# A change to a kernel

A Trainium2 kernel in raw Bass. Each change is traced through the code before it is run; then its result is given, and at the end why.

## The inputs

From the reference program:

~~~python
kernel_name = 'mk_decoder_preln_d1_seqx_r4_d7a339'
~~~

The reference program's inputs, by name, type and shape:

~~~text
x: float32 [8, 256, 512]
ctx_2048: float32 [8, 256, 512]
L0_attn_q_w: float32 [512, 512]
L0_attn_q_b: float32 [512]
L0_attn_k_w: float32 [512, 512]
L0_attn_k_b: float32 [512]
L0_attn_v_w: float32 [512, 512]
L0_attn_v_b: float32 [512]
L0_attn_o_w: float32 [512, 512]
L0_attn_o_b: float32 [512]
L0_xattn_ssm_kernel: float32 [32, 512]
L0_xattn_D: float32 [32]
L0_ffn_gate_weight: float32 [16, 512]
L0_ffn_expert_bias: float32 [16]
L0_ffn_gate_proj: float32 [16, 256, 512]
L0_ffn_up_proj: float32 [16, 256, 512]
L0_ffn_down_proj: float32 [16, 512, 256]
L0_ffn_shared_gate: float32 [256, 512]
L0_ffn_shared_up: float32 [256, 512]
L0_ffn_shared_down: float32 [512, 256]
~~~

## The kernel

This version passes the check below. Parts that the changes do not touch are left out, as marked.

~~~python
from contextlib import ExitStack
import numpy as np
import concourse.bass as bass
from concourse import mybir
F32 = mybir.dt.float32
F32R = mybir.dt.float32r
I32 = mybir.dt.int32
U32 = mybir.dt.uint32
ALU = mybir.AluOpType
ACT = mybir.ActivationFunctionType
AX_X = mybir.AxisListType.X
P = 128
B, S, D = 8, 256, 512
NT = B * S // P
TPB = S // P
DC = D // P
# ... lines 17 to 20 left out
NE, I_FF = 16, 256
IC = I_FF // P
TOPK = 4
SLOT_T = 2
SLOT = SLOT_T * P
NSLOT = B * S * TOPK // SLOT + NE - 1
NSLOT += NSLOT % 2
NROW = NSLOT * SLOT
NCOL = NROW // P
# ... lines 30 to 32 left out
KPAD = P - 1 + D
def decoder_program(nc, x, ctx2, qwT, kwT, vwT, owT, q_b, k_b, v_b, o_b, ssm, dskip, gateT, ebias,
                    gu_w, dn_w, c_ident, c_block, c_head, c_lt4, c_tri, c_free, c_slotk,
                    c_tok, out):
    with ExitStack() as ctx:
        def sb(name, shape, dt=F32):
            return ctx.enter_context(nc.sbuf_tensor(name, shape, dt))
        def sem(name):
            return ctx.enter_context(nc.semaphore(name))
        kpad_d = nc.dram_tensor("kpad_d", (CH, KPAD + 1), F32).ap()
        xs_d = nc.dram_tensor("xs_d", (B * S + P, D), F32).ap()
        PS = ctx.enter_context(nc.psum_tensor("PS", [P, 8, 512], F32))
        X = sb("X", [P, NT, D])
        ident = sb("ident", [P, P])
        nhalf = sb("nhalf", [P, TPB])
        Tz = [sb(f"Tz{k}", [P, D]) for k in range(2)]
        C2 = [sb(f"C2{k}", [P, DC * B, 2 * CD]) for k in range(2)]
        QY = sb("QY", [P, DC, B, S])
        wstage = QY[:].rearrange("p c b s -> p (c b s)").rearrange("p (w c n) -> p w c n", w=4, c=DC)
# ... lines 52 to 54 left out
        WH = sb1("WH", [P, 4, DC, D], F32R)
        WL = sb1("WL", [P, 4, DC, D], F32R)
        qb = sb1("qb", [P, DC])
        kb = sb1("kb", [P, D])
        vb = sb1("vb", [P, D])
        ob = sb1("ob", [P, D])
# ... lines 61 to 66 left out
        xn = [sb1(f"xn{i}", [P, TPB, D]) for i in range(2)]
        xTh = sb1("xTh", [P, DC, S], F32R)
        xTl = sb1("xTl", [P, DC, S], F32R)
        qE = sb1("qE", [P, DC, S])
# ... lines 71 to 119 left out
        def wait_apart(eng, semaphore, value):
            if eng.engine not in passed:
                passed[eng.engine] = sem(f"passed_{len(passed)}")
            eng.wait_ge(semaphore, value)
            eng.sem_inc(passed[eng.engine], 1)
# ... lines 125 to 129 left out
        def _(sp):
            sp.dma_start(ident[:], c_ident).then_inc(consts_in, 16)
# ... lines 132 to 149 left out
        def rstd(pool, ln, b):
            wait_apart(pool, mvs[ln], TPB * (b + 1))
            nc.gpsimd.tensor_scalar(ve[ln][:], mv[ln][:, :, 1], LN_EPS, None, ALU.add).then_inc(ves[ln], 1)
# ... lines 153 to 155 left out
        def _(pool):
# ... lines 157 to 168 left out
            nc.gpsimd.tensor_tensor(WL[:, 3], wstage[:, 3], WH[:, 3].bitcast(F32), ALU.subtract).then_inc(wo_lo, 1)
# ... lines 170 to 176 left out
        def _(act):
            def split_hi(i):
                act.wait_ge(w_in[i], 16)
                act.activation(WH[:, i], wstage[:, i], ACT.Copy).then_inc(w_hi, 1)
            def x_hi(b):
                for t in range(TPB):
                    act.wait_ge(trs[0], TPB * b + t + 1)
                    act.activation(xTh[:, :, t * P:(t + 1) * P], PS[:, 6 + t].rearrange("p (c n) -> p c n", c=DC),
                                   ACT.Copy).then_inc(xT_hi, 1)
# ... lines 186 to 197 left out
            def a_hi(b):
                for t in range(TPB):
                    act.wait_ge(aT_ps, TPB * b + t + 1)
                    act.activation(aTh[:, :, t * P:(t + 1) * P], PS[:, 6 + t].rearrange("p (c n) -> p c n", c=DC),
                                   ACT.Copy).then_inc(aT_hi, 1)
            def qy_evac(b):
                for t in range(TPB):
                    wait_apart(act, trs[1], TPB * b + t + 1)
                    act.activation(QY[:, :, b, t * P:(t + 1) * P], PS[:, 6 + t].rearrange("p (c n) -> p c n", c=DC),
                                   ACT.Copy).then_inc(qy_done, 1)
            def step(b, first=False, last=False):
                q_evac(b)
                k_evac(b)
                if not first:
                    a_hi(b - 1)
                if not last:
                    x_hi(b + 1)
                if not first:
                    qy_evac(b - 1)
# ... lines 217 to 229 left out
        def _(dve):
# ... lines 231 to 239 left out
            def ln_norm(ln, b):
                dve.wait_ge(rss[ln], b + 1)
                dve.wait_ge(trs[ln], TPB * b)
                for t in range(TPB):
                    dve.tensor_scalar(xn[ln][:, t], X[:, TPB * b + t], mv[ln][:, t, 0:1], rs[ln][:, t:t + 1],
                                      ALU.subtract, ALU.mult).then_inc(xns[ln], 1)
            def x_lo(b):
                for t in range(TPB):
                    dve.wait_ge(xT_hi, TPB * b + t + 1)
                    dve.tensor_tensor(xTl[:, :, t * P:(t + 1) * P], PS[:, 6 + t].rearrange("p (c n) -> p c n", c=DC),
                                      xTh[:, :, t * P:(t + 1) * P].bitcast(F32), ALU.subtract).then_inc(xT_lo, 1)
            def qp(b):
                dve.wait_ge(q_act, (DC + 1) * (b + 1))
                dve.tensor_tensor(qpT[:], qE[:], qR[:], ALU.add).then_inc(qp_done, 1)
            def k_bias(b):
                for t in range(TPB):
                    dve.wait_ge(k_ps, TPB * b + t + 1)
                    dve.tensor_tensor(kt[:, t], PS[:, t], kb[:], ALU.add).then_inc(kt_done, 1)
# ... lines 258 to 260 left out
            def k_phi(b):
                for t in range(TPB):
                    dve.wait_ge(k_act, TPB * b + t + 1)
                    dve.scalar_tensor_tensor(out=kp[:, t], in0=kt[:, t], scalar=0.0, in1=kE[:, t], op0=ALU.max,
                                             op1=ALU.add).then_inc(kp_done, 1)
            def v_bias(b):
                for t in range(TPB):
                    dve.wait_ge(v_ps, TPB * b + t + 1)
                    dve.tensor_tensor(v1[:, t, :, 0:P], PS[:, 2 + t].rearrange("p (c n) -> p c n", c=DC),
                                      vb[:].rearrange("p (c n) -> p c n", c=DC), ALU.add).then_inc(v_done, 1)
            def kv_mask(b):
                dve.wait_ge(kv_ps, b + 1)
                for h in range(2):
                    ps = PS[:, 4 + h, 0:2 * (P + 1)].rearrange("p (c n) -> p c n", c=2)
                    dve.tensor_tensor(KV[:, 2 * h:2 * h + 2], ps[:, :, 0:P],
                                      block[:].unsqueeze(1).broadcast_to([P, 2, P]), ALU.mult).then_inc(kv_done, 1)
                    dve.tensor_tensor(KS[:, 2 * h:2 * h + 2], ps[:, :, P:P + 1].broadcast_to([P, 2, HEADS]),
                                      headm[:, 2 * h:2 * h + 2], ALU.mult).then_inc(kv_done, 1)
            def att_norm(b):
                dve.wait_ge(att_ps, TPB * (b + 1))
                dve.tensor_scalar(dn[:], PS[:, 2, 0:TPB * HEADS], ATT_EPS, None, ALU.add).then_inc(dn_done, 1)
# ... lines 282 to 289 left out
            def a_lo(b):
                for t in range(TPB):
                    dve.wait_ge(aT_hi, TPB * b + t + 1)
                    dve.tensor_tensor(aTl[:, :, t * P:(t + 1) * P], PS[:, 6 + t].rearrange("p (c n) -> p c n", c=DC),
                                      aTh[:, :, t * P:(t + 1) * P].bitcast(F32), ALU.subtract).then_inc(aT_lo, 1)
            def x_add(b):
                for t in range(TPB):
                    dve.wait_ge(o_ps, TPB * b + t + 1)
                    dve.tensor_tensor(xo[:, t], PS[:, 6 + t], ob[:], ALU.add).then_inc(xo_done, 1)
                for t in range(TPB):
                    dve.wait_ge(xo_done, TPB * b + t + 1)
                    dve.tensor_tensor(X[:, TPB * b + t], X[:, TPB * b + t], xo[:, t], ALU.add).then_inc(x1_done, 1)
            def step(b, first=False, last=False):
                if not first:
                    att_norm(b - 1)
                if not last:
                    ln_stats(0, b + 1)
                qp(b)
                if not last:
                    ln_norm(0, b + 1)
                k_bias(b)
                if not first:
                    a_lo(b - 1)
                k_phi(b)
                v_bias(b)
                if not first:
                    x_add(b - 1)
                kv_mask(b)
                if not first:
                    ln_stats(1, b - 1)
                if not last:
                    x_lo(b + 1)
                if not first:
                    ln_norm(1, b - 1)
# ... lines 324 to 328 left out
            dve.tensor_tensor(kpad[:, P - 1:P], kpad[:, P - 1:P], dsk[:], ALU.add).then_inc(kpad_done, 1)
            for i in range(3):
                dve.wait_ge(w_hi, i + 1)
                dve.tensor_tensor(WL[:, i], wstage[:, i], WH[:, i].bitcast(F32), ALU.subtract).then_inc(w_lo, 1)
# ... lines 333 to 345 left out
        def _(pe):
# ... lines 347 to 405 left out
            def t2(b):
                pe.wait_ge(xns[1], TPB * (b + 1))
                pe.wait_ge(xo_done, TPB * (b + 1))
                pe.wait_ge(xT_lo, TPB * (b + 3) if not isinstance(b, int) else TPB * min(b + 3, B))
                transpose_tiles(xn[1], 6, trs[1])
            def step(b, first=False, last=False):
                qproj(b)
                pe.wait_ge(w_lo, 2)
                pe.wait_ge(at_done, TPB * b)
                token_proj(1, xTh, xTl, 0, k_ps)
                if not first:
                    att_t(b - 1)
                pe.wait_ge(w_lo, 3)
                token_proj(2, xTh, xTl, 2, v_ps)
                if not first:
                    pe.wait_ge(wo_lo, 1)
                    oproj(b - 1)
                kv(b)
                if not last:
                    t1(b + 1)
                att(b)
                if not first:
                    t2(b - 1)
# ... lines 429 to 449 left out
        zrow = sb("zrow", [P, D])
        gw_in, zero_done, zero_out = sem("gw_in"), sem("zero_done"), sem("zero_out")
# ... lines 452 to 471 left out
        QYh = QY[:].rearrange("p c b s -> p (c b) s")
        with nc.Block() as block_:
            @block_.sync
            def _(sp):
                load_expert(sp, NE, 1)
                sp.dma_start(gw[:], gateT.rearrange("(c p) n -> p c n", p=P)).then_inc(gw_in, 16)
                sp.wait_ge(zero_done, 1)
                sp.dma_start(xs_d[B * S:], zrow[:]).then_inc(zero_out, 16)
                sp.dma_start(out[B * S:], zrow[:]).then_inc(zero_out, 16)
                with sp.Fori(0, CH // 2 - 1) as i:
                    for k in range(2):
                        sp.wait_ge(conv_ps[k], DC * (i + 1))
                        load_head(sp, 2 * i + 2 + k, k)
            @block_.gpsimd
            def _(pool):
                def products(i, k):
# ... lines 488 to 492 left out
                    nc.gpsimd.tensor_tensor(o[:, :, 0:4 * CD].rearrange("p a (s j) -> p a s j", s=4),
                                            a[:, :, 0:CD].unsqueeze(2).broadcast_to([P, LB, 4, CD]), shifted,
                                            ALU.mult).then_inc(prod_done[k], 1)
                    nc.gpsimd.tensor_tensor(o[:, :, 4 * CD:], a[:, :, 0:4], a[:, :, 4:8], ALU.mult).then_inc(prod_done[k], 1)
                def half_term(i, k):
# ... lines 498 to 500 left out
                    nc.gpsimd.tensor_tensor(term[k][:, :, 7].rearrange("p a (t j) -> p a t j", t=2),
                                            Y[k][:, :, 4 * CD:].unsqueeze(2).broadcast_to([P, LB, 2, 4]),
                                            Q2[k][:, :, 4:12].rearrange("p a (t j) -> p a t j", t=2),
                                            ALU.mult).then_inc(term_pool[k], 1)
                nc.gpsimd.memset(zrow[:], 0.0).then_inc(zero_done, 1)
# ... lines 506 to 518 left out
            def _(act):
                act.wait_ge(gw_in, 16)
                act.activation(gwh[:], gw[:], ACT.Copy).then_inc(fixed_hi, 1)
                act.wait_ge(ws_in[1], 32)
                act.activation(wh[1][:], ws[1][:], ACT.Copy).then_inc(fixed_hi, 1)
                def pair_of_heads(i):
                    for k in range(2):
                        wait_apart(act, reduced[k], i)
                        act.activation(Q2[k][:].rearrange("p a (t j) -> p a t j", t=2),
                                       QYh[:, :, bass.ds((2 * i + k) * CD, CD)].unsqueeze(2).broadcast_to([P, LB, 2, CD]),
                                       ACT.Copy).then_inc(q2_done[k], 1)
                        for c in range(DC):
                            act.wait_ge(conv_ps[k], DC * i + c + 1)
                            act.activation(Y[k][:, c * B:(c + 1) * B].rearrange("p b n -> p (b n)"),
                                           PS[:, DC * k + c, 0:B * NPAIR], ACT.Copy).then_inc(y_done[k], 1)
# ... lines 534 to 537 left out
            def _(dve):
# ... lines 539 to 550 left out
                def reduce(i, k):
                    dve.wait_ge(term_dve[k], NM * (i + 1))
                    wait_apart(dve, term_pool[k], i + 1)
                    dve.tensor_reduce(QYh[:, :, bass.ds((2 * i + k) * CD, CD)],
                                      term[k][:].rearrange("p a s m -> p a m s"), AX_X, ALU.add).then_inc(reduced[k], 1)
                dve.wait_ge(fixed_hi, 1)
                dve.tensor_tensor(gwl[:], gw[:], gwh[:].bitcast(F32), ALU.subtract).then_inc(fixed_lo, 1)
                dve.wait_ge(fixed_hi, 2)
                dve.tensor_tensor(wl[1][:], ws[1][:], wh[1][:].bitcast(F32), ALU.subtract).then_inc(fixed_lo, 1)
                with dve.Fori(0, CH // 2) as i:
# ... lines 561 to 564 left out
            def _(pe):
# ... lines 566 to 575 left out
                with pe.Fori(1, CH // 2) as i:
                    pair_of_heads(i)
        st2.close()
        x3h = [sb(f"x3h{p}", [P, DC, P], F32R) for p in range(2)]
        x3l = [sb(f"x3l{p}", [P, DC, P], F32R) for p in range(2)]
        sg = [sb(f"sg{p}", [P, I_FF]) for p in range(2)]
        hh = [sb(f"hh{p}", [P, I_FF]) for p in range(2)]
# ... lines 583 to 588 stand in the diff
        ysl = [sb3(f"ysl{p}", [P, DC, P]) for p in range(2)]
        xn3 = [sb3(f"xn3{p}", [P, D]) for p in range(2)]
        bst3 = [sb3(f"bn_stat3{p}", [P, 6]) for p in range(2)]
        mv3 = [sb3(f"mean_var3{p}", [P, 2]) for p in range(2)]
        ve3 = [sb3(f"var_eps3{p}", [P, 1]) for p in range(2)]
        rs3 = [sb3(f"rstd3{p}", [P, 1]) for p in range(2)]
        def pair(name):
            return [sem(f"{name}{p}") for p in range(2)]
        ysl_done, t3_ps, x2_done, bn3, mv3s, ve3s, rs3s, xn3_done = (
            pair(n) for n in ("ysl_done", "t3_ps", "x2_done", "ln2_bn", "ln2_mv", "ln2_ve", "ln2_rstd", "ln2_xn"))
# ... lines 599 to 602 left out
        def split_psum(act, dve, ps, n, hi, lo, ready, hi_done, lo_done, bank, width):
            if act is not None:
                act.wait_ge(ready, n + 1)
                act.activation(hi[:], bank, ACT.Copy).then_inc(hi_done, 1)
            else:
                dve.wait_ge(hi_done, n + 1)
                dve.tensor_tensor(lo[:], bank, hi[:].bitcast(F32), ALU.subtract).then_inc(lo_done, 1)
        def three_pass(pe, out_, lh, ll, rh, rl, first, last):
            pe.matmul(out_, lh, rh, start=first, stop=False)
# ... lines 612 to 624 left out
        with nc.Block() as block_:
            @block_.sync
            def _(sp):
                with sp.Fori(0, B) as i:
                    for p in range(2):
                        sp.wait_ge(xn3_done[p], i + 1)
                        sp.dma_start(xs_d[bass.ds((TPB * i + p) * P, P)], xn3[p][:]).then_inc(xs_out[p], 16)
                for p in range(2):
                    sp.wait_ge(x3_done[p], B)
                sp.dma_start(out[0:B * S].rearrange("(t p) n -> p t n", p=P), X[:]).then_inc(x3_out, 16)
                sp.wait_ge(x3_out, 16)
                sp.wait_ge(zero_out, 32)
                for p in range(2):
# ... lines 638 to 661 stand in the diff
                def silu(i, p):
                    act.wait_ge(gu_ps[p], i + 1)
                    act.activation(sg[p][:], PS[:, 3 + p, 0:I_FF], ACT.Silu).then_inc(silu_done[p], 1)
                def hid_hi(i, p):
# ... lines 666 to 680 stand in the diff
                def x2(i, p):
                    dve.wait_ge(t3_ps[p], i + 1)
                    dve.tensor_tensor(X[:, TPB * i + p], X[:, TPB * i + p], PS[:, 0], ALU.add).then_inc(x2_done[p], 1)
                    wait_apart(dve, x2_done[p], i + 1)
                    dve.bn_stats(bst3[p][:], X[:, TPB * i + p]).then_inc(bn3[p], 1)
                    wait_apart(dve, bn3[p], i + 1)
                    dve.bn_aggr(mv3[p][:], bst3[p][:]).then_inc(mv3s[p], 1)
                def norm(i, p):
                    dve.wait_ge(xs_out[p], 16 * i)
                    dve.wait_ge(t4_ps[p], i)
                    dve.wait_ge(rs3s[p], i + 1)
                    dve.tensor_scalar(xn3[p][:], X[:, TPB * i + p], mv3[p][:, 0:1], rs3[p][:], ALU.subtract,
                                      ALU.mult).then_inc(xn3_done[p], 1)
                def x_lo(i, p):
                    dve.wait_ge(x3_hi[p], i + 1)
                    dve.tensor_tensor(x3l[p][:], bank_chunks(1), x3h[p][:].bitcast(F32), ALU.subtract).then_inc(x3_lo[p], 1)
# ... lines 697 to 702 left out
                def hid_lo(i, p):
                    dve.wait_ge(h_hi[p], i + 1)
                    dve.tensor_tensor(hTl[p][:], bank_chunks(5, IC), hTh[p][:].bitcast(F32), ALU.subtract).then_inc(h_lo[p], 1)
                def add_shared(i, p):
# ... lines 707 to 725 stand in the diff
                step(1, 1)
# ... lines 727 to 733 stand in the diff
            def _(pe):
                def t3(i, p, before):
                    pe.wait_ge(ysl_done[p], i + 1)
                    pe.wait_ge(x2_done[1 - p], before)
                    for c in range(DC):
                        mm = pe.transpose(PS[:, 0, c * P:(c + 1) * P], ysl[p][:, c], ident[:])
                    mm.then_inc(t3_ps[p], 1)
                def t4(i, p, before):
                    pe.wait_ge(xn3_done[p], i + 1)
                    pe.wait_ge(x3_lo[1 - p], before)
                    for c in range(DC):
                        mm = pe.transpose(PS[:, 1, c * P:(c + 1) * P], xn3[p][:, c * P:(c + 1) * P], ident[:])
                    mm.then_inc(t4_ps[p], 1)
# ... lines 747 to 751 left out
                def t5(i, p, before):
                    pe.wait_ge(h_done[p], i + 1)
                    pe.wait_ge(h_lo[1 - p], before)
                    for c in range(IC):
# ... lines 756 to 763 stand in the diff
                    router(i, p, i + p)
                    if not first:
# ... lines 766 to 775 stand in the diff
                step(1, 0)
                step(1, 1)
# ... lines 778 to 784 stand in the diff
                down(pe, 1, 1, dn_ps[1])
        st3.close()
        W4 = sb("W4", [P, NT, TOPK])
        IDX = sb("IDX", [P, NCOL], U32)
        WPOS = sb("WPOS", [P, NCOL])
        ES = sb("ES", [P, NSLOT], I32)
        st4 = ExitStack()
        def sb4(name, shape, dt=F32):
            return st4.enter_context(nc.sbuf_tensor(name, shape, dt))
        eb = sb4("eb", [P, NE])
        lt4 = sb4("lt4", [P, 4, 4])
        tri = sb4("tri", [P, P])
        free = sb4("free", [P, P])
        slotk = sb4("slotk", [P, B * S // SLOT])
        tok = sb4("tok", [P, NT + 1])
        ones = sb4("ones", [P, P])
        SC = sb4("SC", [P, NT, NE])
        BI = sb4("BI", [P, NT, NE])
        MB = sb4("MB", [P, NT, NE])
        g_hi, g_lo = sb4("g_hi", [P, NT * 4, 2]), sb4("g_lo", [P, NT * 4, 2])
        g_a, g_b, g_c, GS = (sb4(n, [P, NT * 4]) for n in ("g_a", "g_b", "g_c", "GS"))
        g_gt, g_eq = sb4("g_gt", [P, NT, 4, 4]), sb4("g_eq", [P, NT, 4, 4])
        V8 = sb4("V8", [P, NT, 8])
        I8 = sb4("I8", [P, NT, 8], U32)
        EF = sb4("EF", [P, NT, TOPK])
        OH = sb4("OH", [P, NT, TOPK, NE])
        OT = sb4("OT", [P, NT, TOPK, NE])
        WS = sb4("WS", [P, NT, TOPK])
        dsum, drec = sb4("dsum", [P, NT]), sb4("drec", [P, NT])
        SEL = sb4("SEL", [P, NT, NE])
        TOT = sb4("TOT", [P, NT, NE])
        acc = [sb4(f"acc{i}", [P, NT, NE]) for i in range(2)]
        NSK = sb4("NSK", [P, NE, B * S // SLOT])
        NS = sb4("NS", [P, NE])
        se = [sb4(f"se{i}", [P, NE]) for i in range(2)]
        base = sb4("base", [P, NE])
        POS = sb4("POS", [P, NT, NE])
        DEST = sb4("DEST", [P, NT, TOPK])
        DI, LOWI, HII = (sb4(n, [P, NT, TOPK], I32) for n in ("DI", "LOWI", "HII"))
        LOW, HIF, TOKV = (sb4(n, [P, NT, TOPK]) for n in ("LOW", "HIF", "TOKV"))
        SLE = sb4("SLE", [P, NSLOT, NE])
# ... lines 826 to 831 left out
        hot_used = [sem(f"hot_used{r}") for r in range(TOPK)]
        with nc.Block() as block_:
# ... lines 834 to 842 left out
            def _(pe):
# ... lines 844 to 849 left out
                def place(t, first=False, last=False):
                    for r in range(TOPK):
                        pe.wait_ge(hot_done, 3 * (TOPK * t + r + 1))
# ... lines 853 to 863 left out
            def _(dve):
                steps = [0]
                def link(ins):
                    steps[0] += 1
                    ins.then_inc(chain, 1)
                    dve.wait_ge(chain, steps[0])
                def tt(o, a, b, op):
                    link(dve.tensor_tensor(o, a, b, op))
# ... lines 872 to 910 left out
                dve.tensor_reduce(SEL[:], OH[:].rearrange("p t r e -> p t e r"), AX_X, ALU.add).then_inc(sel_done, 1)
# ... lines 912 to 921 left out
                while k < NT:
                    nxt = acc[n % 2]
                    link(dve.tensor_copy(nxt[:, 0:k], cur[:, 0:k]))
                    tt(nxt[:, k:], cur[:, k:], cur[:, 0:NT - k], ALU.add)
                    cur, k, n = nxt, 2 * k, n + 1
                tt(NSK[:], cur[:, NT - 1].unsqueeze(2).broadcast_to([P, NE, B * S // SLOT]),
                   slotk[:].unsqueeze(1).broadcast_to([P, NE, B * S // SLOT]), ALU.is_gt)
                reduce(NS[:], NSK[:])
                tt(POS[:], cur[:], TOT[:], ALU.subtract)
                cur, k, n = NS, 1, 0
                while k < NE:
                    nxt = se[n % 2]
                    link(dve.tensor_copy(nxt[:, 0:k], cur[:, 0:k]))
                    tt(nxt[:, k:], cur[:, k:], cur[:, 0:NE - k], ALU.add)
                    cur, k, n = nxt, 2 * k, n + 1
                ends = cur
                tt(base[:], ends[:], NS[:], ALU.subtract)
                link(dve.tensor_scalar(base[:], base[:], float(SLOT), None, ALU.mult))
                tt(SLE[:], ends[:].unsqueeze(1).broadcast_to([P, NSLOT, NE]),
                   free[:, 0:NSLOT].unsqueeze(2).broadcast_to([P, NSLOT, NE]), ALU.is_le)
                reduce(ESF[:], SLE[:])
                link(dve.tensor_scalar(ES[:], ESF[:], float(NE - 1), None, ALU.min))
                tt(POS[:], POS[:], base[:].unsqueeze(1).broadcast_to([P, NT, NE]), ALU.add)
                tt(POS[:].rearrange("p t e -> p (t e)"), POS[:].rearrange("p t e -> p (t e)"), PS[:, 0, 0:NT * NE], ALU.add)
                tt(OT[:], OH[:], POS[:].unsqueeze(2).broadcast_to([P, NT, TOPK, NE]), ALU.mult)
                reduce(DEST[:], OT[:])
                link(dve.tensor_copy(DI[:], DEST[:]))
                link(dve.tensor_scalar(LOWI[:], DI[:], P - 1, None, ALU.bitwise_and))
                link(dve.tensor_scalar(HII[:], DI[:], 7, None, ALU.arith_shift_right))
                link(dve.tensor_copy(LOW[:], LOWI[:]))
                link(dve.tensor_copy(HIF[:], HII[:]))
                tt(TOKV[:], tok[:, 0:NT].unsqueeze(2).broadcast_to([P, NT, TOPK]), LOW[:], ALU.subtract)
                def one_hots(t):
                    for r in range(TOPK):
                        dve.wait_ge(hot_used[r], t)
                        dve.tensor_scalar(lowhot[r][:], free[:], LOW[:, t, r:r + 1], None, ALU.is_equal).then_inc(hot_done, 1)
                        dve.tensor_scalar(colhot[r][:, 0], free[:, 0:NCOL], HIF[:, t, r:r + 1], TOKV[:, t, r:r + 1],
                                          ALU.is_equal, ALU.mult).then_inc(hot_done, 1)
                        dve.tensor_scalar(colhot[r][:, 1], free[:, 0:NCOL], HIF[:, t, r:r + 1], W4[:, t, r:r + 1],
                                          ALU.is_equal, ALU.mult).then_inc(hot_done, 1)
                one_hots(0)
                with dve.Fori(1, NT) as t:
                    one_hots(t)
                dve.wait_ge(hot_used[TOPK - 1], NT)
                link(dve.tensor_scalar(IDX[:], PS[:, 2, 0:NCOL], tok[:, NT:NT + 1], None, ALU.add))
                link(dve.tensor_copy(WPOS[:], PS[:, 2, NCOL:2 * NCOL]))
        st4.close()
        RING = 2 * SLOT_T
        NIT = NSLOT // 2
        idx = [sb(f"idx{q}", [P, 1], U32) for q in range(RING)]
        idy = [sb(f"idy{q}", [P, 1], U32) for q in range(RING)]
        xg = [sb(f"xg{q}", [P, D]) for q in range(RING)]
        yo = [sb(f"yo{q}", [P, D]) for q in range(RING)]
        def ring(name):
            return [sem(f"{name}{q}") for q in range(RING)]
        xg_in = ring("xg_in")
        idx_done, idy_done = sem("idx_done"), sem("idy_done")
        yo_done = sem("yo_done")
        def count(i, q):
            return B + 2 * i + q // 2
        add_out = sem("add_out")
        w5_hi, w5_lo, w5_lop, ws5_in = pair("w5_hi"), pair("w5_lo"), pair("w5_lop"), pair("ws5_in")
        HALVES = ((0, 3), (3, DC + IC))
        def next_slot(i, q):
            return i + (q + 2) // RING, (q // 2 + 1) % 2
        with nc.Block() as block_:
            @block_.sync
            def _(sp):
# ... lines 990 to 995 left out
                with sp.Fori(0, NIT - 1) as i:
# ... lines 997 to 1002 left out
            def _(pool):
                def ahead(i, q, n):
                    return i + (q + n) // RING, (q + n) % RING
                def gather(i, q):
                    nc.gpsimd.tensor_copy(idx[q][:], IDX[:, bass.ds(RING * i + q, 1)]).then_inc(idx_done, 1)
                    wait_apart(pool, idx_done, RING * i + q + 1)
                    nc.gpsimd.indirect_dma_start(out=xg[q][:], out_offset=None, in_=xs_d,
                                                 in_offset=bass.IndirectOffsetOnAxis(ap=idx[q][:, 0:1], axis=0)
                                                 ).then_inc(xg_in[q], 16)
                def scatter(i, q):
# ... lines 1013 to 1019 stand in the diff
                def w_lo_pool(i, w, half):
                    c = HALVES[half][1] - 1
                    pool.wait_ge(w5_hi[w], 2 * i + half + 1)
# ... lines 1023 to 1036 stand in the diff
                w_lo_pool(0, 0, 1)
                for q in range(RING):
                    step(0, q, first=True)
                with pool.Fori(1, NIT - 1) as i:
                    for q in range(RING):
                        step(i, q)
                for q in range(RING):
                    step(NIT - 1, q, last=True)
                scatter(NIT - 1, 2)
                scatter(NIT - 1, 3)
                pool.wait_ge(add_out, 16 * RING * NIT)
            @block_.scalar
            def _(act):
                def x_hi(i, q):
                    p, n = q % 2, count(i, q)
                    act.wait_ge(t4_ps[p], n + 1)
                    act.activation(x3h[p][:], bank_chunks(p), ACT.Copy).then_inc(x3_hi[p], 1)
                def silu(i, q):
                    p, n = q % 2, count(i, q)
                    act.wait_ge(gu_ps[p], n + 1)
                    act.activation(sg[p][:], PS[:, 3 + p, 0:I_FF], ACT.Silu).then_inc(silu_done[p], 1)
                def hid_hi(i, q):
                    p, n = q % 2, count(i, q)
                    act.wait_ge(t5_ps[p], n + 1)
                    act.activation(hTh[p][:], bank_chunks(5, IC), ACT.Copy).then_inc(h_hi[p], 1)
                def w_hi_part(i, w, half):
                    a, b = HALVES[half]
                    act.wait_ge(ws5_in[w], 32 * (i + 1))
                    act.activation(wh[w][:, a:b], ws[w][:, a:b], ACT.Copy).then_inc(w5_hi[w], 1)
                def step(i, q, last=False):
                    if not (last and q == RING - 1):
                        x_hi(i + (q + 1) // RING, (q + 1) % RING)
                    if not (last and q >= 2):
# ... lines 1070 to 1075 stand in the diff
                with act.Fori(0, NIT - 1) as i:
                    for q in range(RING):
                        step(i, q)
                for q in range(RING):
                    step(NIT - 1, q, last=True)
            @block_.vector
            def _(dve):
                def x_lo(i, q):
                    p, n = q % 2, count(i, q)
                    dve.wait_ge(x3_hi[p], n + 1)
                    dve.tensor_tensor(x3l[p][:], bank_chunks(p), x3h[p][:].bitcast(F32), ALU.subtract).then_inc(x3_lo[p], 1)
# ... lines 1087 to 1092 left out
                def hid_lo(i, q):
                    p, n = q % 2, count(i, q)
                    dve.wait_ge(h_hi[p], n + 1)
                    dve.tensor_tensor(hTl[p][:], bank_chunks(5, IC), hTh[p][:].bitcast(F32), ALU.subtract).then_inc(h_lo[p], 1)
                def y_out(i, q):
                    p, n = q % 2, count(i, q)
                    if not (isinstance(i, int) and i == 0):
                        dve.wait_ge(add_out, 16 * (RING * i + q - RING + 1))
                    dve.wait_ge(dn_ps[p], n + 1)
                    dve.tensor_copy(yo[q][:], PS[:, 6 + p]).then_inc(yo_done, 1)
                def w_lo_part(i, w, half):
                    a, b = HALVES[half]
                    dve.wait_ge(w5_hi[w], 2 * i + half + 1)
                    dve.tensor_tensor(wl[w][:, a:b - 1], ws[w][:, a:b - 1], wh[w][:, a:b - 1].bitcast(F32), ALU.subtract
                                      ).then_inc(w5_lo[w], 1)
                def step(i, q, first=False, last=False):
                    if not (last and q == RING - 1):
                        x_lo(i + (q + 1) // RING, (q + 1) % RING)
                    if not (last and q >= 2):
                        w_lo_part(*next_slot(i, q), q % 2)
                    hidden(i, q)
                    if not (first and q == 0):
                        y_out(*((i, q - 1) if q else (i - 1, RING - 1)))
                    hid_lo(i, q)
                w_lo_part(0, 0, 0)
                w_lo_part(0, 0, 1)
                x_lo(0, 0)
                for q in range(RING):
                    step(0, q, first=True)
                with dve.Fori(1, NIT - 1) as i:
                    for q in range(RING):
                        step(i, q)
                for q in range(RING):
                    step(NIT - 1, q, last=True)
# ... lines 1127 to 1157 left out
                def step(i, q, first=False, last=False):
                    if not (last and q == RING - 1):
                        t6(i + (q + 1) // RING, (q + 1) % RING)
                    gu5(i, q)
                    if not (first and q == 0):
                        down5(*((i, q - 1) if q else (i - 1, RING - 1)))
                    t7(i, q)
# ... lines 1165 to 1176 left out
def lay_out(x, ctx_2048, L0_attn_q_w, L0_attn_q_b, L0_attn_k_w, L0_attn_k_b, L0_attn_v_w, L0_attn_v_b,
# ... lines 1178 to 1180 left out
    f = np.ascontiguousarray
    c = np.asarray(ctx_2048).reshape(B, CH, CD, DC, P)[..., ::-1].transpose(1, 4, 3, 0, 2)
    c = np.concatenate([c, c], axis=-1)
    g = np.concatenate([np.asarray(L0_ffn_gate_proj), np.asarray(L0_ffn_shared_gate)[None]])
    u = np.concatenate([np.asarray(L0_ffn_up_proj), np.asarray(L0_ffn_shared_up)[None]])
    d = np.concatenate([np.asarray(L0_ffn_down_proj), np.asarray(L0_ffn_shared_down)[None]])
    gu = np.concatenate([g, u], axis=1).transpose(0, 2, 1).reshape(NE + 1, DC, P, 2 * I_FF).transpose(0, 2, 1, 3)
    dn = d.transpose(0, 2, 1).reshape(NE + 1, IC, P, D).transpose(0, 2, 1, 3)
    p = np.arange(P)
    e = np.arange(NE)
    vals = [
        f(x), f(c), f(np.asarray(L0_attn_q_w).T), f(np.asarray(L0_attn_k_w).T), f(np.asarray(L0_attn_v_w).T),
        f(np.asarray(L0_attn_o_w).T), f(np.asarray(L0_attn_q_b).reshape(DC, P).T), f(L0_attn_k_b), f(L0_attn_v_b), f(L0_attn_o_b),
        f(L0_xattn_ssm_kernel), f(np.asarray(L0_xattn_D)[:, None]), f(np.asarray(L0_ffn_gate_weight).T),
        f(L0_ffn_expert_bias), f(gu), f(dn),
        np.eye(P, dtype=np.float32),
        (p[:, None] // HD == p[None, :] // HD).astype(np.float32),
        ((np.arange(DC)[:, None] * GPD + p[:, None, None] // HD) == np.arange(HEADS)).astype(np.float32),
        np.broadcast_to((np.arange(4)[None, :] < np.arange(4)[:, None]).astype(np.float32), (P, 4, 4)).copy(),
        (p[:, None] < p[None, :]).astype(np.float32),
        np.broadcast_to(p.astype(np.float32), (P, P)).copy(),
        np.broadcast_to(np.arange(B * S // SLOT, dtype=np.float32) * SLOT, (P, B * S // SLOT)).copy(),
        np.concatenate([np.arange(NT)[None, :] * P + p[:, None] - B * S, B * S + p[:, None]], axis=1).astype(np.float32),
    ]
    return dict(zip(_NAMES, vals))
def kernel(**inputs):
    import concourse.bacc as _bacc
    from concourse import mybir as _mybir
    from concourse.bass_utils import run_bass_kernel_spmd as _run
    nc = _bacc.Bacc("TRN2", target_bir_lowering=False, num_devices=1)
    arrays, args = {}, []
    for name, a in lay_out(**inputs).items():
        arrays[f"in_{name}"] = a
        args.append(nc.dram_tensor(f"in_{name}", a.shape, _mybir.dt.from_np(a.dtype), kind="ExternalInput").ap())
    out = nc.dram_tensor("out_y", (B * S + P, D), F32, kind="ExternalOutput").ap()
    decoder_program(nc, *args, out)
    r = _run(nc, [arrays], core_ids=[0])
    return r.results[0]["out_y"][:B * S].reshape(B, S, D)
~~~

## The check

Each version is built for the chip and then run in the instruction-level simulator with its race detector on. The run must end, and the outputs must be finite and agree with the reference within bounds. A version can fail by a data race, a semaphore race, a deadlock, NaN or inf, wrong values, a read of memory that it has not written, or a refusal by the build. The simulator fills memory that was never written with NaN and refuses most reads of bytes that still belong to an earlier tile. The race detector takes semaphore waits and drains, with what follows from them, as order. Queue order serves between TensorE's matmuls and transposes, except in the row-tile case below; on another engine it does not order a compute instruction's write after an earlier compute instruction's read, whatever the distance. It also counts as data races, when nothing orders them, two engines on one PSUM bank and 32-partition quadrant, reads included; two matmuls from different row tiles of one tiling mode into one bank and quadrant; and two Pool instructions in which different Q7 cores both read or both write the same 16 partitions, the cores being counted from each operand's start partition. A wait on an engine's compute instruction covers its earlier compute instructions. Most reads of SBUF or PSUM bytes last written under another tensor's name are refused, padding included.

## Change 1, to the kernel above

~~~diff
--- before.py
+++ after.py
@@ -583,6 +583,7 @@
         hTh = [sb(f"hTh{p}", [P, IC, P], F32R) for p in range(2)]
         hTl = [sb(f"hTl{p}", [P, IC, P], F32R) for p in range(2)]
         LG = sb("LG", [P, NT, NE])
+        table_row = sb("table_row", [P, 1])
         st3 = ExitStack()
         def sb3(name, shape, dt=F32):
             return st3.enter_context(nc.sbuf_tensor(name, shape, dt))
@@ -638,24 +639,20 @@
                     sp.wait_ge(xs_out[p], 16 * B)
             @block_.gpsimd
             def _(pool):
-                def stage_y(i, p):
-                    wait_apart(pool, t3_ps[p], i)
-                    nc.gpsimd.tensor_copy(ysl[p][:], QY[:, :, i, p * P:(p + 1) * P]).then_inc(ysl_done[p], 1)
                 def rstd3(i, p):
                     wait_apart(pool, mv3s[p], i + 1)
                     nc.gpsimd.tensor_scalar(ve3[p][:], mv3[p][:, 1:2], LN_EPS, None, ALU.add).then_inc(ve3s[p], 1)
                     pool.wait_ge(ve3s[p], i + 1)
                     nc.gpsimd.tensor_tensor(rs3[p][:], ve3[p][:], nhalf[:, 0:1], ALU.pow).then_inc(rs3s[p], 1)
-                stage_y(0, 0)
-                stage_y(0, 1)
-                with pool.Fori(0, B - 1) as i:
+                with pool.Fori(0, B) as i:
                     for p in range(2):
                         rstd3(i, p)
-                        stage_y(i + 1, p)
-                for p in range(2):
-                    rstd3(B - 1, p)
             @block_.scalar
             def _(act):
+                def stage_y(i, p, first=False):
+                    if not first:
+                        wait_apart(act, t3_ps[p], i)
+                    act.activation(ysl[p][:], QY[:, :, i, p * P:(p + 1) * P], ACT.Copy).then_inc(ysl_done[p], 1)
                 def x_hi(i, p):
                     act.wait_ge(t4_ps[p], i + 1)
                     act.activation(x3h[p][:], bank_chunks(1), ACT.Copy).then_inc(x3_hi[p], 1)
@@ -666,15 +663,23 @@
                     act.wait_ge(t5_ps[p], i + 1)
                     act.activation(hTh[p][:], bank_chunks(5, IC), ACT.Copy).then_inc(h_hi[p], 1)
                 def step(i, p, last=False):
+                    if not last or p == 0:
+                        x_hi(i + p, 1 - p)
                     silu(i, p)
-                    if not last:
-                        x_hi(i + p, 1 - p)
+                    if not last and not (p == 1 and isinstance(i, int) and i == B - 2):
+                        stage_y(i + 1 + p, 1 - p)
                     hid_hi(i, p)
+                act.activation(table_row[:], ident[:, 0:1], ACT.Silu)
+                stage_y(0, 0, first=True)
+                stage_y(0, 1, first=True)
+                stage_y(1, 0)
                 x_hi(0, 0)
-                with act.Fori(0, B - 1) as i:
+                with act.Fori(0, B - 2) as i:
                     for p in range(2):
                         step(i, p)
-                step(B - 1, 0)
+                step(B - 2, 0)
+                step(B - 2, 1)
+                step(B - 1, 0, last=True)
                 step(B - 1, 1, last=True)
             @block_.vector
             def _(dve):
@@ -707,19 +712,22 @@
                     dve.wait_ge(dn_ps[p], i + 1)
                     dve.tensor_tensor(X[:, TPB * i + p], X[:, TPB * i + p], PS[:, 6 + p], ALU.add).then_inc(x3_done[p], 1)
                 def step(i, p, first=False, last=False):
+                    if not last or p == 0:
+                        x_lo(i + p, 1 - p)
                     if not last:
-                        x2(i + p, 1 - p)
-                        norm(i + p, 1 - p)
+                        x2(i + 1, p)
                     hidden(i, p)
+                    if not last:
+                        norm(i + 1, p)
                     logits(i, p)
                     if not first:
                         add_shared(i + p - 1, 1 - p)
-                    if not last:
-                        x_lo(i + p, 1 - p)
                     hid_lo(i, p)
                 x2(0, 0)
                 norm(0, 0)
+                x2(0, 1)
                 x_lo(0, 0)
+                norm(0, 1)
                 step(0, 0, first=True)
                 step(0, 1)
                 step(1, 0)
@@ -727,7 +735,7 @@
                 with dve.Fori(2, B - 1) as i:
                     for p in range(2):
                         step(i, p)
-                step(B - 1, 0)
+                step(B - 1, 0, last=True)
                 step(B - 1, 1, last=True)
                 add_shared(B - 1, 1)
             @block_.tensor
@@ -756,8 +764,10 @@
                         mm = pe.transpose(PS[:, 5, c * P:(c + 1) * P], hh[p][:, c * P:(c + 1) * P], ident[:])
                     mm.then_inc(t5_ps[p], 1)
                 def step(i, p, first=False, last=False):
+                    if not last or p == 0:
+                        t4(i + p, 1 - p, i + 1)
                     if not last:
-                        t3(i + p, 1 - p, i + 1)
+                        t3(i + 1, p, i + p + 1)
                     pe.wait_ge(x3_lo[p], i + 1)
                     pe.wait_ge(h_done[p], i)
                     gate_up(pe, p, 1, gu_ps[p])
@@ -766,10 +776,9 @@
                         pe.wait_ge(h_lo[1 - p], i + p)
                         pe.wait_ge(x3_done[1 - p], i + p - 1)
                         down(pe, 1 - p, 1, dn_ps[1 - p])
-                    if not last:
-                        t4(i + p, 1 - p, i + 1)
                     t5(i, p, i + p)
                 t3(0, 0, 0)
+                t3(0, 1, 1)
                 t4(0, 0, 0)
                 step(0, 0, first=True)
                 step(0, 1)
@@ -778,7 +787,7 @@
                 with pe.Fori(2, B - 1) as i:
                     for p in range(2):
                         step(i, p)
-                step(B - 1, 0)
+                step(B - 1, 0, last=True)
                 step(B - 1, 1, last=True)
                 pe.wait_ge(h_lo[1], B)
                 pe.wait_ge(x3_done[1], B - 1)
@@ -1013,7 +1022,8 @@
                     nc.gpsimd.tensor_copy(idy[q][:], IDX[:, bass.ds(RING * i + q, 1)]).then_inc(idy_done, 1)
                     wait_apart(pool, idy_done, RING * i + q + 1)
                     wait_apart(pool, yo_done, RING * i + q + 1)
-                    wait_apart(pool, add_out, 16 * (RING * i + q))
+                    if q % 2 == 0:
+                        wait_apart(pool, add_out, 16 * (RING * i + q))
                     nc.gpsimd.indirect_dma_start(out=out, out_offset=bass.IndirectOffsetOnAxis(ap=idy[q][:, 0:1], axis=0),
                                                  in_=yo[q][:], in_offset=None, compute_op=ALU.add
                                                  ).then_inc(add_out, 16)
@@ -1023,14 +1033,14 @@
                     nc.gpsimd.tensor_tensor(wl[w][:, c], ws[w][:, c], wh[w][:, c].bitcast(F32), ALU.subtract
                                             ).then_inc(w5_lop[w], 1)
                 def step(i, q, first=False, last=False):
-                    if not (first and q < 2):
-                        scatter(i if q >= 2 else i - 1, (q - 2) % RING)
                     if not (last and q >= 1):
                         i3, q3 = ahead(i, q, 3)
                         wait_apart(pool, t4_ps[q3 % 2], count(i3, q3) - 1)
                         gather(i3, q3)
                     if not (last and q >= 2):
                         w_lo_pool(*next_slot(i, q), q % 2)
+                    if not (first and q < 2):
+                        scatter(i if q >= 2 else i - 1, (q - 2) % RING)
                 for q in range(3):
                     gather(0, q)
                 w_lo_pool(0, 0, 0)
@@ -1070,6 +1080,7 @@
                         w_hi_part(*next_slot(i, q), q % 2)
                     silu(i, q)
                     hid_hi(i, q)
+                act.activation(table_row[:], ident[:, 0:1], ACT.Silu)
                 w_hi_part(0, 0, 0)
                 w_hi_part(0, 0, 1)
                 x_hi(0, 0)
~~~

### Trace

1. Hunks in order.
 - `table_row` [P,1] is added outside `st3`.
 - Pool loses `stage_y`; `rstd3` now loops 0..B-1.
 - ACT gains `stage_y` (QY to `ysl`, `ysl_done`, `t3_ps`) and a Silu into `table_row`; `x_hi` moves ahead of `silu`.
 - The DVE step reorders `x_lo`, `x2` and `norm`; `x2(0,1)` and `norm(0,1)` join the prelude.
 - The PE step puts `t4` first and then `t3(i+1,p)`, on banks 1 and 0.
 - In the expert block, `scatter` waits on `add_out` only for even q, Pool's step puts gather before scatter, and ACT gains a second Silu into `table_row`.

2. `table_row`: ACT writes one column from `ident`, an SBUF operand loaded in the first block. Nothing reads `table_row`, so no unwritten bytes are consumed. The two writes are on one engine in two different blocks. Growth is 4 bytes of data per partition. Closed.

3. `stage_y` on ACT, fp32 SBUF to SBUF, is a legal Copy. The prelude stages (0,0) and (0,1) without a wait, then (1,0) behind `wait_apart(act, t3_ps[0], 1)`.
 - Step (0,0) stages (1,1) behind `t3_ps[1] >= 1`; step (0,1) stages (2,0) behind `t3_ps[0] >= 2`.
 - With B = 8 the loop covers i = 0..5, and (5,1) stages (7,0). Step (6,0) stages (7,1), and (6,1) is excluded by its condition. Steps at i = 7 stage none.
 - Each half gets 8 stages, and a `ysl[p]` rewrite always follows the transpose that read it.

4. Are banks 0 and 1 still handed over safely?
 - `t3` runs (0,0), (0,1), (1,0), (1,1), and so on. `t3(0,1,1)` waits `x2_done[0] >= 1`, `t3(1,0,1)` waits `x2_done[1] >= 1`, and `t3(1,1,2)` waits `x2_done[0] >= 2`. Each waits for the preceding tile's reader.
 - `t4(0,1,1)` waits `x3_lo[0] >= 1`; `t4(1,0,1)` waits `x3_lo[1] >= 1`. `x_lo` itself waits on `x3_hi`, so both readers of bank 1 are finished.
 - At i = 7, step (7,0) issues `t4(7,1)` and no t3; (7,1) issues neither. Counts agree.

5. Does the earlier `x_hi` overwrite `x3h[1-p]` while matmuls still read it? It waits `t4_ps[1-p] >= i+p+1`. That t4 is issued after the previous step's gate_up and router on TensorE; the Trainium skill (TensorE) states that matmuls complete in program order. The wait covers those reads.

6. Can `x2(i+1,p)` overwrite `mv3[p]` while `norm(i,p)` reads it?
 - For x2(1,0), DVE first runs `x_lo(0,1)`, whose wait `x3_hi[1] >= 1` comes through `t4_ps[1]` from `xn3_done[1] >= 1`. That covers norm(0,1) and the earlier norm(0,0).
 - For x2(1,1), `x_lo(1,0)` leads back to `xn3_done[0] >= 2`, which covers norm(0,1).
 - Pool's reads of `mv3` and `ve3` are covered by norm's `rs3s` wait; Pool's next rewrite of `rs3` waits on the next `mv3s`. These hold.

7. Deadlock in that block?
 - DVE step (0,0) needs `x3_hi[1] = 1`, from t4(0,1), from norm(0,1) and x_lo(0,0), both in the prelude. x2(1,0) needs `t3_ps[0] = 2`, from the prelude `stage_y(1,0)` and x2(0,1).
 - Step (3,0) takes `ysl` half 0, staged in ACT step (2,1).
 - Step (7,0) needs t4(7,1), fed by norm(7,1) in step (6,1). No cycle appears.

8. Pool's new order in the expert block: at (0,0), `gather(0,3)` waits `t4_ps[1] >= count(0,3) - 1 = 8`, already reached in the previous block. At (1,0), gather(1,3) waits `t4_ps[1] >= 10`, which is tile (0,3)'s transpose, issued by PE in step (0,2). The scatter now behind it serves a tile two steps back, while `y_out` needs add counts from much older tiles. The printed lines show no cycle; SP's load lines are left out.

9. Now `if q % 2 == 0: wait_apart(pool, add_out, 16 * (RING * i + q))`.
 - Scatter (0,0) waits 0 and is issued. Scatter (0,1) waits only on `idy_done` and `yo_done >= 2`, then is issued. Nothing waits for the first to land, so both are in flight, each raising the same `add_out` by 16.
 - Scatter (0,2) waits 32, then (0,3) follows with no add wait. A middle trip, i = 12, has 192 at q = 0 and 200 * 4 / 25 * 7 as no constant of the code; corrected in step 10.

10. For i = 12 the even waits are 16·48 = 768 and 16·50 = 800; odd q has none. At the last trip, i = 23, they are 1472 and 1504. The final wait is 16·4·24 = 1536, a full total and sound.

11. Who else waits on `add_out`? `y_out` has `dve.wait_ge(add_out, 16 * (RING * i + q - RING + 1))`.
 - y_out(1,0) waits 16·1 = 16, meant to say that scatter (0,0) has finished reading `yo[0]`. At y_out(23,2), scatters (22,2) and (22,3) may both be counting. Part of the last 16 it counts can come from (22,3), for example 9 plus 7.
 - The Trainium skill (DMA) says exactly this: two DMAs in flight on one semaphore let a wait pass before the earlier one has landed, and one queue does not order completions.
 - y_out(1,1) waits 32, the pair's total, and is sound. y_out(1,2) waits 48, again mid-pair. y_out(12,0) waits 16·45 = 720 and y_out(23,2) waits 16·95 = 1520, both mid-pair.
 - Could another wait on DVE before y_out(1,0) order it? Its `dn_ps` wait concerns PE, but the `x3_hi` wait of x_lo(1,2), earlier on DVE, rests through `t4_ps` on gather(1,2), which Pool issues after scatter (0,0) and before (0,1). Pool's wait of 32 before scatter (0,2) is on Pool's queue, and no printed DVE wait rests on that scatter. At y_out(23,2) no gather follows scatter (22,2), so there the ambiguity stands, and with it the overwrite of `yo[2]`.

12. Do the paired accumulates touch the same `out` rows? A pair is one expert slot, so real tokens differ. Padding gets `tok[:, NT]` = B·S + p, so when both tiles pad partition p they accumulate into one row unordered. The skill's DMA rules say such additions can be lost. The padding weight comes from unwritten matmul positions, hence zero, and those rows are cut from the result. This is a data race on DRAM wherever both tiles pad, which rests on the routing, or on every pair if the detector takes the whole tensor.

13. The decoder-side reordering closes. The expert block does not: `add_out` is shared by two concurrent DMAs and met mid-pair by `y_out`, on every schedule and for any routing. The overlap of padding rows is a close rival but depends on the data and on how finely rows are tracked. The forecast is a semaphore race on `add_out`, with a data race on `out` next in likelihood.

Verdict before the run: it fails with a semaphore race (chance of passing: 12 in 100).

### Result

The version failed with a data race.

~~~text
RaceCondition: Single-core race (core 0)
READ(out_y) without proper synchronization with prior op WRITE(out_y) that updates add_out to 688, but this READ only waited on add_out >= 672. Both are SDMA packets (numbered per (queue, engine) ring, over the whole run, in the order their producers registered them): prior is packet #98 on SWDGE queue 0 (qPoolDynamic) engine 12; current is packet #100 on SWDGE queue 0 (qPoolDynamic) engine 12: same ring (engine 12), but no packet from #98 up to (not including) #100 carries DMB, and a bit on the later packet itself orders nothing before it. Remedy: DMB on the earlier packet (or one between the [cut]
Prior Instruction I-3280 :  PL DMACopy out=[dt.float32@out_y_set:[[512, 2176], [1, 512]]] in=[dt.float32@yo2_set:[[512, 128], [1, 512]], dt.uint32@idy2_set:[[1, 128], [1, 1]], R[Pool_last_index_3278]] queue=qPoolDynamic mode=Copy oob_is_err=True cce_op=AluOpType.add single_packet=False ant_dge_precooked=False  update:S[add_out]+=16
Current Instruction I-3320 :  PL DMACopy out=[dt.float32@out_y_set:[[512, 2176], [1, 512]]] in=[dt.float32@yo3_set:[[512, 128], [1, 512]], dt.uint32@idy3_set:[[1, 128], [1, 1]], R[Pool_last_index_3318]] queue=qPoolDynamic mode=Copy oob_is_err=True cce_op=AluOpType.add single_packet=False ant_dge_precooked=False  update:S[add_out]+=16
~~~

## Trying a fix

Step 12 found this fault. Prior I-3280 from `yo2` is scatter (10,2), raising `add_out` to 688 = 16·43; current I-3320 from `yo3` is scatter (10,3), covered only by (10,2)'s even wait, 672 = 16·42. Odd q needs its own wait. The message is cut after the remedy begins.

~~~diff
--- before.py
+++ after.py
@@ -1023,6 +1023,5 @@
                     wait_apart(pool, idy_done, RING * i + q + 1)
                     wait_apart(pool, yo_done, RING * i + q + 1)
-                    if q % 2 == 0:
-                        wait_apart(pool, add_out, 16 * (RING * i + q))
+                    wait_apart(pool, add_out, 16 * (RING * i + q))
                     nc.gpsimd.indirect_dma_start(out=out, out_offset=bass.IndirectOffsetOnAxis(ap=idy[q][:, 0:1], axis=0),
                                                  in_=yo[q][:], in_offset=None, compute_op=ALU.add
~~~

Scatter (10,3) now waits for 688, so every accumulate follows the one before it. That also makes the totals `y_out` waits for unambiguous, closing the mid-pair fault of step 11. Pool's new gather-first order stays: scatter k-1 lands before scatter k, and `y_out` for tile k needs only scatter k-4, so no cycle appears. The remaining risk is a later fault hidden by this one, perhaps involving left-out load lines; it weighs little. Chance of passing: 90 in 100.

The patched version passed the check.

The patched version passed, which confirms that an accumulate wait before every scatter clears the reported race; it was not run on a chip. The patch cures the fault. It gives up the overlap of a pair's scatters, which neither colliding padding rows nor the mid-pair wait of y_out(23,2) allows, and keeps the change's other hunks. Distinct padding rows per tile, starting at the `tok[:, NT:NT + 1]` column, could keep the overlap, but the mid-pair wait of y_out(23,2) would stay.

## Why change 1 failed

By the Trainium skill's DMA page, an accumulate reads its destination and writes it later, and one ring does not order a read after an earlier write. Before the change the wait before every scatter held them apart. Slot 21 is likely the first whose two tiles pad the same partition.

On a chip the DMA page says additions can be lost, but only in rows that `[:B * S]` discards. This race should not harm the returned result (not run).

The trace in hindsight. Step 12 found the cause; step 13 called it "a close rival" and put the semaphore first, "on every schedule", without checking which the detector reports. `SLOT` groups and the single `tok[:, NT:NT + 1]` column already showed that any slot with under 128 entries collides. Steps 12 and 13 are wrong that a collision depends on the routing: 8192 entries over 16 experts fill at most 47 of the 48 slots, so the last slot is always all padding and its two tiles collide on every partition.

No report of `add_out` as a semaphore race came before this one; the mid-pair wait of y_out(23,2) is real by the DMA page, and whether it would have been reported is not run. The patched version closes it too: scatter (22,3) is issued after a wait for the 1456 that y_out(23,2) counts.

Step 12's whole-tensor alternative falls too: 21 earlier pairs drew no report. Its "unwritten matmul positions" is wrong: one-hots write zeros there.

Step 11's y_out(23,2) waits 16·91 = 1456, not 1520. Step 9's 192 and its garbled product are wrong; step 10 has 768.

To carry over. When a wait between two accumulating DMAs is dropped because their rows differ, check the padding indices too: rows shared by both are read and written with no order, even if the result is discarded.
